# A change to a kernel

A Trainium2 kernel in Tile for eight cores. Each change is traced through the code before it is run; then its result is given, and at the end why.

## The inputs

From the reference program:

~~~python
kernel_name = 'mk_sandwich_d1_jaxref_r4_0585ee'
~~~

The reference program's inputs, by name, type and shape, before any split over the cores:

~~~text
L0_attn_x: bfloat16 [4, 1024, 256]
L0_attn_Wq: bfloat16 [256, 256]
L0_attn_bq: bfloat16 [256]
L0_attn_Wk: bfloat16 [256, 256]
L0_attn_bk: bfloat16 [256]
L0_attn_Wv: bfloat16 [256, 256]
L0_attn_bv: bfloat16 [256]
L0_attn_W1: bfloat16 [256, 256]
L0_attn_b1: bfloat16 [256]
L0_attn_W2: bfloat16 [1024, 256]
L0_attn_b2: bfloat16 [1024]
L0_attn_W3: bfloat16 [256, 1024]
L0_attn_b3: bfloat16 [256]
L0_ffn_Wq: bfloat16 [256, 256]
L0_ffn_Wk: bfloat16 [256, 256]
L0_ffn_Wv: bfloat16 [256, 256]
L0_ffn_Wo: bfloat16 [256, 256]
L0_ffn_g1: bfloat16 [256]
L0_ffn_b1: bfloat16 [256]
L0_ffn_g2: bfloat16 [256]
L0_ffn_b2: bfloat16 [256]
L0_ffn_Wg: bfloat16 [256, 8]
L0_ffn_W1: bfloat16 [8, 256, 128]
L0_ffn_W2: bfloat16 [8, 128, 256]
~~~

## The kernel

This version passes the check below. Parts that the changes do not touch are left out, as marked.

~~~python
import math
from contextlib import ExitStack
import concourse.bass as bass
from concourse import mybir
from concourse.kernels.custom_comms.operand import DstId, remote_transfer
from concourse.libnrt import (
    TRN2_NUM_CORES_PER_NODE,
    PhysicalAddress,
    get_dma_mask_from_physical,
    logical_to_physical_core_id,
)
from concourse.masks import make_identity
A = mybir.ActivationFunctionType
ALU = mybir.AluOpType
AX = mybir.AxisListType
F32 = mybir.dt.float32
BF = mybir.dt.bfloat16
NODE = TRN2_NUM_CORES_PER_NODE
EPS = 1e-5
LN_SCALE = 65536.0
def input_shard_spec():
    return {"L0_attn_x": ("core_a", None, None)}
# ... lines 23 to 40 left out
def kernel(tc, ins, outs):
    nc = tc.nc
    P = 128
    EN = mybir.EngineType
# ... lines 45 to 48 left out
    const = st.enter_context(tc.tile_pool(name="const", bufs=1))
    wk = st.enter_context(tc.tile_pool(name="wk", bufs=2))
    wb = st.enter_context(tc.tile_pool(name="wb", bufs=1))
    ptp = st.enter_context(tc.tile_pool(name="ptp", bufs=4))
    pss = st.enter_context(tc.tile_pool(name="pss", bufs=2, space=bass.MemoryType.PSUM))
    pso = st.enter_context(tc.tile_pool(name="pso", bufs=1, space=bass.MemoryType.PSUM))
    psg = st.enter_context(tc.tile_pool(name="psg", bufs=3, space=bass.MemoryType.PSUM))
    D, S, G, Y = nc.vector, nc.scalar, nc.gpsimd, nc.sync
    cols = [0]
    class T:
        @staticmethod
        def matmul(o, lhsT, rhs, **kw):
            n = 1
            for v in o.shape[1:]:
                n *= v
            cols[0] += n * lhsT.shape[0] // P
            return nc.tensor.matmul(o, lhsT=lhsT, rhs=rhs, **kw)
        @staticmethod
        def transpose(o, i, idn):
            cols[0] += i.shape[0]
            return nc.tensor.transpose(o, i, idn)
    st.enter_context(tc.manual_schedule())
    S.preload_act_table_set("natural_log_exp_and_others")
    X = ins["L0_attn_x"]
    NT = 1024
    xb = [const.tile([P, 8, 256], BF, name=f"x{b}") for b in range(2)]
    xo = [const.tile([P, 2, 256], BF, name=f"xo{b}") for b in range(2)]
    def load_x(b, h):
        Y.dma_start(
            out=xb[b][:, 4 * h : 4 * h + 4, :].rearrange("p (q t) d -> p q t d", t=2),
            in_=X[b, 512 * h : 512 * h + 512].rearrange("(q p t) d -> p q t d", p=P, t=2),
        )
    def wload(name, src, shape, eng=Y):
        t = const.tile(shape, BF, name=name)
        eng.dma_start(out=t[:], in_=src)
        return t
    def rows(k):
        return ins[k][:, :].rearrange("(o p) i -> p o i", p=P)
    ident = const.tile([P, P], BF, name="ident")
    make_identity(nc, ident[:])
    for t in range(4):
        Y.dma_start(
            out=xb[0][:, 2 * t : 2 * t + 2, :], in_=X[0, 256 * t : 256 * t + 256].rearrange("(p t) d -> p t d", t=2)
        )
    VEC = [
# ... lines 94 to 96 left out
    vrow = const.tile([24, P], BF, name="vrow")
# ... lines 98 to 107 left out
    w31 = wload("w31", rows("L0_attn_W3"), [P, 2, 1024])
    b3row = wload("b3row", ins["L0_attn_b3"][None, :], [1, 256])
    pid = nc.partition_id()
    quarter = pid % 4
    for b in range(2):
        Y.dma_start(
            out=xo[b][:], in_=X[b, bass.ds(quarter * 256, 256), :].rearrange("(p t) d -> p t d", t=2)
        )
    load_x(1, 0)
# ... lines 117 to 122 left out
    w1e = const.tile([P, 2, 8, 128], BF, name="w1e")
# ... lines 124 to 127 left out
    w2e = wload("w2e", ins["L0_ffn_W2"][:, :, :].rearrange("e p d -> p e d"), [P, 8, 256])
    ones = const.tile([P, 256], BF, name="ones")
    D.memset(ones[:], 1.0)
    epsb = const.tile([P, 3], F32, name="epsb")
    D.memset(epsb[:, 0:1], EPS)
    D.memset(epsb[:, 1:2], EPS * EPS)
    D.memset(epsb[:, 2:3], 0.5 * math.log(LN_SCALE))
    sel = const.tile([8, 8, P], BF, name="sel")
    D.tensor_copy(sel[:], ident[0:8, 0:8].unsqueeze(2).to_broadcast([8, 8, P]))
    identf = const.tile([P, P], F32, name="identf")
    D.tensor_copy(identf[:], ident[:])
    pmask = const.tile([P, 4], F32, name="pmask")
    D.tensor_reduce(
        out=pmask[:], in_=ident[:].rearrange("p (j e d) -> p e j d", e=4, d=16), axis=AX.XY, op=ALU.add
    )
    xna = [const.tile([P, 8, 258], BF, name=f"xna{b}") for b in range(2)]
    kt2 = [const.tile([P, 2, NT], BF, name=f"kt2_{b}") for b in range(2)]
    q2 = [const.tile([P, 2, 4, 256], BF, name=f"q2_{b}") for b in range(2)]
    va = [const.tile([P, 8, 16, 32], BF, name=f"va{b}") for b in range(2)]
    zr = [const.tile([P, 3, 2, 256], BF, name=f"zr{b}") for b in range(2)]
    zo = [const.tile([P, 2, 256], BF, name=f"zo{b}") for b in range(2)]
    gath = const.tile([P, 8, 2, 2, 256], BF, name="gath")
    u1 = [const.tile([P, 2, 256], F32, name=f"u1_{b}") for b in range(2)]
    nb1 = [const.tile([P, 2], F32, name=f"nb1_{b}") for b in range(2)]
    mx1 = [const.tile([P, 2], F32, name=f"mx1_{b}") for b in range(2)]
    rx1 = [const.tile([P, 2], F32, name=f"rx1_{b}") for b in range(2)]
    x2 = [const.tile([P, 2, 256], F32, name=f"x2_{b}") for b in range(2)]
    fin = [const.tile([P, 2, 256], BF, name=f"fin{b}") for b in range(2)]
    onT = [const.tile([P, 2, 256], BF, name=f"onT{b}") for b in range(2)]
    rd2 = [const.tile([P, 2, 16], F32, name=f"rd2_{b}") for b in range(2)]
    for b in range(2):
        D.memset(xna[b][:, :, 256:258], 1.0)
    def g_ps(shape, dt=F32):
        return psg.tile(shape, dt, name="g")
    def transp(dst, src, idn=None):
        T.transpose(dst, src, ident[:] if idn is None else idn)
    def rstd_of(dst, var, scale, bias_col):
        S.activation(dst, var, A.Ln, scale=scale, bias=epsb[:, bias_col : bias_col + 1])
        S.activation(dst, dst, A.Exp, scale=-0.5)
    def stats(src, mv):
        s6 = wk.tile([P, 6], F32, name="s6")
        D.bn_stats(s6[:], src)
        D.bn_aggr(mv, s6[:])
    def neg_prod(dst, a, b):
        D.scalar_tensor_tensor(out=dst, in0=a, scalar=-1.0, in1=b, op0=ALU.mult, op1=ALU.mult)
    def d_apply(dst, src, mean, rstd):
        D.tensor_scalar(out=dst, in0=src, scalar1=mean, scalar2=rstd, op0=ALU.subtract, op1=ALU.mult)
    W = {}
    vec = const.tile([P, 24], F32, name="vec")
    vecb = const.tile([P, 24], BF, name="vecb")
    def vcol(k, i):
        return vec[:, voff[k] + i : voff[k] + i + 1]
    def vcolb(k, i):
        return vecb[:, voff[k] + i : voff[k] + i + 1]
    def prep_vec():
        vps = g_ps([P, 24], BF)
        transp(vps[:], vrow[:], ident[0:24, 0:24])
        D.tensor_copy(vec[:], vps[:])
        D.tensor_copy(vecb[:], vps[:])
    def warm(n):
        ps = pso.tile([P, 256], F32, name="o")
        for _ in range(n):
            T.matmul(ps[:], lhsT=ones[:, 0:128], rhs=ones[:], start=True, stop=True)
    def warm_g(n):
        ps = g_ps([P, 256])
        while n > 0:
            w = min(n, 256)
            T.matmul(ps[:, 0:w], lhsT=ones[:, 0:128], rhs=ones[:, 0:w], start=True, stop=True)
            n -= w
    def copy_on(eng, dst, src):
        (S.copy if eng is S else D.tensor_copy)(dst, src)
    def wT_gen(name, blocks, shape, engs):
        dst = const.tile(shape, BF, name=name)
        W[name] = dst
        flat = dst[:].rearrange("p a b -> p (a b)")
        for n, s in enumerate(range(0, len(blocks), 4)):
            blk = blocks[s : s + 4]
            ps = pso.tile([P, 4 * P], BF, name="o") if n % 2 else g_ps([P, 4 * P], BF)
            for k, bl in enumerate(blk):
                transp(ps[:, k * P : k * P + P], bl)
            copy_on(engs[n % len(engs)], flat[:, s * P : (s + 4) * P], ps[:])
            yield
    def blk22(w):
        return [w[:, o, 128 * i : 128 * i + 128] for i in range(2) for o in range(2)]
    def prep_wc():
        wcT = const.tile([P, 2, 256], BF, name="wcT")
# ... lines 214 to 229 left out
        b1p = const.tile([P, 2], F32, name="b1p")
        D.tensor_tensor(
            out=b1p[:], in0=bps[:], in1=vec[:, voff["L0_attn_b1"] : voff["L0_attn_b1"] + 2], op=ALU.add
        )
        W["b1p"] = b1p
    def prep_mlp():
        yield from wT_gen("w1T", blk22(w11), [P, 2, 256], [D])
        prep_wc()
        yield
        yield from wT_gen(
            "w2T", [w21[:, o, 128 * i : 128 * i + 128] for i in range(2) for o in range(8)], [P, 2, 1024], [S]
        )
        yield from wT_gen(
            "w3T", [w31[:, o, 128 * i : 128 * i + 128] for i in range(8) for o in range(2)], [P, 8, 256], [D]
        )
    def prep_scale():
        for nm, w in (("wk", wkf), ("wq", wqf), ("wv", wvf)):
            s = wkf if nm == "wk" else const.tile([P, 2, 256], BF, name=nm + "s")
            for i in range(2):
                G.tensor_scalar(
                    out=s[:, i], in0=w[:, i], scalar1=vcol("L0_ffn_g1", i), scalar2=None, op0=ALU.mult
                )
            W[nm] = s
        W["w1s"], W["wgs"] = w1e, wg
    def prep_scale2():
        for i in range(2):
            G.tensor_scalar(
                out=W["wgs"][:, i], in0=wg[:, i], scalar1=vcol("L0_ffn_g2", i), scalar2=None, op0=ALU.mult
            )
            G.tensor_scalar(
                out=W["w1s"][:, i].rearrange("p e h -> p (e h)"), in0=w1e[:, i].rearrange("p e h -> p (e h)"),
                scalar1=vcol("L0_ffn_g2", i), scalar2=None, op0=ALU.mult,
            )
    def prep_ffn():
# ... lines 264 to 277 left out
        fb = const.tile([P, 12], F32, name="fb")
        D.tensor_copy(fb[:], bps[:])
        W["fb"] = fb
        cvb = const.tile([P, 2], BF, name="cvb")
# ... lines 282 to 288 left out
        rowb = const.tile([1, 264], BF, name="rowb")
        D.tensor_copy(rowb[:], rps[:])
        W["rowb"] = rowb
        yield
    def flag_of(val, n, lo, hi):
        ok = wk.tile([P, n], BF, name="fok")
        ok2 = wk.tile([P, n], BF, name="fok2")
        D.tensor_scalar(out=ok[:], in0=val, scalar1=lo, scalar2=None, op0=ALU.is_ge)
        D.tensor_scalar(out=ok2[:], in0=val, scalar1=hi, scalar2=None, op0=ALU.is_le)
        D.tensor_tensor(out=ok[:], in0=ok[:], in1=ok2[:], op=ALU.mult)
        yield
        fps = g_ps([1, n])
        T.matmul(fps[:], lhsT=ones[:, 0:1], rhs=ok[:], start=True, stop=True)
        fs = wk.tile([1, 1], F32, name="fs")
        D.reduce_sum(fs[:], fps[:], axis=AX.X)
        fi = wk.tile([1, 1], mybir.dt.int32, name="fi")
        D.tensor_scalar(out=fi[:], in0=fs[:], scalar1=128.0 * n - 0.5, scalar2=None, op0=ALU.is_lt)
        yield fi
    def load_flag(fi):
        return nc.values_load(
            fi[0:1, 0:1], engines=(EN.PE, EN.Activation, EN.DVE), min_val=0, max_val=1,
            skip_runtime_bounds_check_because="a comparison result is 0 or 1",
        )
    L = [dict(), dict()]
    def l1_init(b):
        d = L[b]
        d["mv"] = wk.tile([P, 8, 2], F32, name="mvx")
        d["rs"] = wk.tile([P, 8], F32, name="rsx")
        d["nb"] = wk.tile([P, 8], F32, name="nbx")
        d["s8"] = wk.tile([P, 8, 6], F32, name="s8x")
    def l1_stats(b, t0, t1):
        d = L[b]
        for t in range(t0, t1):
            D.bn_stats(d["s8"][:, t], xb[b][:, t])
        for t in range(t0, t1):
            D.bn_aggr(d["mv"][:, t], d["s8"][:, t])
    def l1_rstd(b, h):
        d, sl = L[b], slice(4 * h, 4 * h + 4)
        rstd_of(d["rs"][:, sl], d["mv"][:, sl, 1], 1.0, 0)
    def l1_nb(b, h):
        d, sl = L[b], slice(4 * h, 4 * h + 4)
        neg_prod(d["nb"][:, sl], d["mv"][:, sl, 0], d["rs"][:, sl])
    def l1_apply(b, t, eng):
        d = L[b]
        if eng is S:
            S.activation(
                xna[b][:, t, 0:256], xb[b][:, t], A.Identity, scale=d["rs"][:, t : t + 1], bias=d["nb"][:, t : t + 1]
            )
        elif eng is G:
            G.tensor_scalar(
                out=xna[b][:, t, 0:256], in0=xb[b][:, t], scalar1=d["mv"][:, t, 0:1], scalar2=d["rs"][:, t : t + 1],
                op0=ALU.subtract, op1=ALU.mult,
            )
        else:
            d_apply(xna[b][:, t, 0:256], xb[b][:, t], d["mv"][:, t, 0:1], d["rs"][:, t : t + 1])
    def l1_xT(b, h, engs):
        d = L[b]
        if h == 0:
            d["xnT"] = wb.tile([P, 2, NT], BF, name="xnT")
        for i in range(2):
            ps = g_ps([P, 512], BF)
            for t in range(4):
                transp(ps[:, t * P : t * P + P], xna[b][:, 4 * h + t, 128 * i : 128 * i + 128])
            copy_on(engs[i], d["xnT"][:, i, 512 * h : 512 * h + 512], ps[:])
    def l1_kmm(b, n, engs, hot=True):
        d = L[b]
        if n == 0:
            d["kT"] = wk.tile([P, 2, NT], BF, name="kT")
            d["ksq"] = wb.tile([P, 2, NT], BF, name="ksq")
        sl = slice(512 * n, 512 * n + 512)
        if hot:
            kp = pss.tile([P, 2, 512], F32, name="s")
            kps = [kp[:, 0], kp[:, 1]]
        else:
            kps = [g_ps([P, 512])[:] for _ in range(2)]
        for o in range(2):
# ... lines 365 to 369 left out
        for o in range(2):
            if engs[o] is D:
                D.tensor_scalar(
                    out=d["kT"][:, o, sl], in0=kps[o], scalar1=vcol("L0_attn_bk", o), scalar2=None, op0=ALU.add
                )
            else:
                S.activation(d["kT"][:, o, sl], kps[o], A.Identity, bias=vcol("L0_attn_bk", o))
    def l1_ksq(b, o, eng, c0=0, c1=1024):
        d = L[b]
        dst, src = d["ksq"][:, o, c0:c1], d["kT"][:, o, c0:c1]
        if eng is D:
            D.tensor_tensor(out=dst, in0=src, in1=src, op=ALU.mult)
        else:
            S.activation(dst, src, A.Square)
    def l1_q(b, sq):
        d = L[b]
        qps = g_ps([P, 2, 256])
        for o in range(2):
            for i in range(2):
                T.matmul(
                    qps[:, o], lhsT=W["wqT"][:, i, 128 * o : 128 * o + 128],
                    rhs=d["xnT"][:, i, bass.ds(quarter * 256, 256)], start=i == 0, stop=i == 1,
                )
        d["qf"] = qf = wk.tile([P, 2, 256], BF, name="qf")
        d["qsq"] = qsq = wb.tile([P, 2, 256], BF, name="qsq")
        for o in range(2):
            D.tensor_scalar(
                out=qf[:, o], in0=qps[:, o], scalar1=vcol("L0_attn_bq", o), scalar2=None, op0=ALU.add
            )
        if sq is S:
# ... lines 400 to 402 left out
    def l1_qnorm(b):
# ... lines 404 to 407 left out
        nq = wb.tile([P, 256], F32, name="nq")
        D.tensor_scalar(out=nq[:], in0=nps[:], scalar1=1e-24, scalar2=None, op0=ALU.max)
        yield
        S.activation(nq[:], nq[:], A.Ln, scale=LN_SCALE)
        rq = wb.tile([P, 256], BF, name="rq")
        S.activation(rq[:], nq[:], A.Exp, scale=-0.5, bias=epsb[:, 2:3])
        yield
        d["qh"] = qh = wk.tile([P, 2, 256], BF, name="qh")
# ... lines 416 to 418 left out
    def l1_knorm(b):
# ... lines 420 to 427 left out
        d["rk"] = rk = wk.tile([P, 8], F32, name="rk")
        D.tensor_scalar(out=rk[:], in0=nkp[:], scalar1=1e-24, scalar2=None, op0=ALU.max)
# ... lines 430 to 433 left out
    def l1_s(b, hot):
        d = L[b]
        kT, qh, rk = d["kT"], d["qh"], d["rk"]
        pt = wb.tile([P, 8, 256], BF, name="pt1")
        d["den"] = den = wk.tile([P, 2], F32, name="den1")
        d["xaT"] = xaT = wb.tile([P, 2, 256], BF, name="xaT")
        n = 4 if hot else 2
        def s_mm(k0):
            sps = pss.tile([P, 4, 256], F32, name="s") if hot else g_ps([P, 2, 256])
            for t in range(n):
                kt = k0 + t
                for o in range(2):
                    T.matmul(
                        sps[:, t], lhsT=kT[:, o, 128 * kt : 128 * kt + 128], rhs=qh[:, o],
                        start=o == 0, stop=o == 1,
                    )
            return sps
        def exps(sps, k0):
            for t in range(n):
                S.activation(pt[:, k0 + t], sps[:, t], A.Exp, scale=rk[:, k0 + t : k0 + t + 1])
        def pv(acc, qt, kts):
            for kt in kts:
                T.matmul(
                    acc[:], lhsT=pt[:, kt, 128 * qt : 128 * qt + 128], rhs=xna[b][:, kt, 0:257],
                    start=kt == 0, stop=kt == 7,
                )
        xa = wk.tile([P, 2, 256], BF, name="xa")
        rd = wk.tile([P, 2], F32, name="rd")
        def norm(acc, qt, eng):
            D.tensor_copy(den[:, qt : qt + 1], acc[:, 256:257])
            D.reciprocal(rd[:, qt : qt + 1], den[:, qt : qt + 1])
            if eng is S:
                S.activation(xa[:, qt], acc[:, 0:256], A.Copy, scale=rd[:, qt : qt + 1])
            else:
                D.tensor_scalar(
                    out=xa[:, qt], in0=acc[:, 0:256], scalar1=rd[:, qt : qt + 1], scalar2=None, op0=ALU.mult
                )
# ... lines 471 to 498 left out
        for qt in range(2):
# ... lines 500 to 504 left out
    def l1_safe(b):
        d = L[b]
        kT, qh, rk, xaT = d["kT"], d["qh"], d["rk"], d["xaT"]
        for qt in range(2):
            sq = wb.tile([P, NT], F32, name="ksq")
            for kt in range(8):
# ... lines 511 to 516 left out
                ss = wk.tile([P, P], F32, name="ss")
# ... lines 518 to 521 left out
            nm = wk.tile([P, 2], F32, name="nm")
            D.reduce_max(nm[:, 0:1], sq[:], axis=AX.X)
            D.tensor_scalar(out=nm[:, 1:2], in0=nm[:, 0:1], scalar1=-1.0, scalar2=None, op0=ALU.mult)
            pq = wb.tile([P, NT], BF, name="pt1")
            S.activation(pq[:], sq[:], A.Exp, bias=nm[:, 1:2])
            acc = g_ps([P, 257])
            for kt in range(8):
                pp = g_ps([P, P], BF)
                transp(pp[:], pq[:, 128 * kt : 128 * kt + 128])
                pts = wk.tile([P, P], BF, name="pts")
                D.tensor_copy(pts[:], pp[:])
                T.matmul(acc[:], lhsT=pts[:], rhs=xna[b][:, kt, 0:257], start=kt == 0, stop=kt == 7)
            rd = wk.tile([P, 1], F32, name="rds")
            D.reciprocal(rd[:], acc[:, 256:257])
            xa = wk.tile([P, 256], BF, name="xas")
# ... lines 537 to 541 left out
    def l1_mlp(b, hot, guard):
# ... lines 543 to 547 left out
        h1 = wb.tile([P, 2, 256], BF, name="h1")
# ... lines 549 to 573 left out
        h2 = wb.tile([P, 8, 256], BF, name="h2")
# ... lines 575 to 593 left out
        z = wb.tile([P, 2, 256], BF, name="z")
        mv = wk.tile([P, 2, 2], F32, name="mvy")
        mv1 = wk.tile([P, 2, 2], F32, name="mv1")
        rs = wk.tile([P, 3, 2], F32, name="rsy")
        ys = [g_ps([P, 256]) for _ in range(2)]
        for qt in range(2):
# ... lines 600 to 613 left out
        s6 = [wk.tile([P, 6], F32, name="s6") for _ in range(2)]
        for qt in range(2):
# ... lines 616 to 620 left out
        for qt in range(2):
# ... lines 622 to 629 left out
        for qt in range(2):
# ... lines 631 to 639 left out
    def l1_x2(b, eng):
        for qt in range(2):
            eng.tensor_scalar(
                out=x2[b][:, qt], in0=u1[b][:, qt], scalar1=mx1[b][:, qt : qt + 1], scalar2=rx1[b][:, qt : qt + 1],
                op0=ALU.subtract, op1=ALU.mult,
            )
    def drain(g):
        for _ in g:
            pass
    def proj_own(b, hot):
        zs = zo[b]
        for t in range(2):
# ... lines 652 to 661 left out
            for e in (0, 2):
# ... lines 663 to 666 left out
                )
            copy_on(S if hot and t == 0 else D, kt2[b][:, t, 0:256], kps[:])
            if t == 0:
                yield
                proj_v(b, 0, zs[:])
            yield
    def proj_v(b, s, zs):
        vps_ = g_ps([P, 2, 256])
        for k in range(2):
            for i in range(2):
                T.matmul(
                    vps_[:, k], lhsT=zs[:, i, 128 * k : 128 * k + 128], rhs=W["wv"][:, i], start=i == 0, stop=i == 1
                )
        D.tensor_copy(
            va[b][:, 2 * s : 2 * s + 2, :, 0:16], vps_[:].rearrange("p k (h d) -> p k h d", d=16)
        )
    def proj_slot(b, s):
        zs = zr[b][:, s - 1]
        kps = g_ps([P, 2, 256])
        for t in range(2):
            for i in range(2):
                T.matmul(
                    kps[:, t], lhsT=W["wk"][:, i, 128 * t : 128 * t + 128], rhs=zs[:, i], start=i == 0, stop=i == 1
                )
        D.tensor_copy(kt2[b][:, :, 256 * s : 256 * s + 256], kps[:])
        yield
        proj_v(b, s, zs)
        yield
    class Unit:
        def __init__(self, b, q0, nq, g, kts, first, last, part=None):
            self.b, self.q0, self.nq, self.g, self.kts = b, q0, nq, g, kts
            self.nk = len(kts)
            self.first, self.last, self.part = first, last, part
    def head_of(g, c):
        return 8 * (g // 2) + 4 * (c // 2) + 2 * (g % 2) + c % 2
    o_cur = {}
    o_part = {}
    def u_s(u):
        t, j = u.g // 2, 2 * (u.g % 2)
        u.sps = pss.tile([P, 2, u.nk, 2, u.nq], F32, name="s")
        for k, kt in enumerate(u.kts):
            for i in range(2):
                r = 64 * i
                T.matmul(
                    u.sps[:, i, k], lhsT=kt2[u.b][r : r + 64, t, 128 * kt : 128 * kt + 128],
                    rhs=q2[u.b][r : r + 64, t, j : j + 2, u.q0 : u.q0 + u.nq], start=True, stop=True,
                )
    def u_exp(u):
        u.pt = ptp.tile([P, 2, u.nk, 2, u.nq], BF, name="pt")
        S.activation(u.pt[:], u.sps[:], A.Exp, scale=0.25)
    def u_pv(u):
        if u.first:
            o_cur[0] = pso.tile([P, u.nq], F32, name="o")
        ops = o_cur[0]
        for k, kt in enumerate(u.kts):
            for c in range(4):
                T.matmul(
                    ops[32 * c : 32 * c + 32, :], lhsT=va[u.b][:, kt, head_of(u.g, c)], rhs=u.pt[:, c // 2, k, c % 2],
                    start=u.first and k == 0, stop=u.last and k == u.nk - 1,
                )
    def finish_group(u):
        nt = u.nq // P
        t0 = u.q0 // P
        if u.part == 0:
            op = const.tile([P, u.nq], F32, name=f"opart{u.g}")
            o_part[u.g] = op
            D.tensor_copy(op[:], o_cur[0][:])
            yield
            return
        osb = wk.tile([P, u.nq], F32, name="osb")
        if u.part == 1:
            D.tensor_tensor(out=osb[:], in0=o_cur[0][:], in1=o_part[u.g][:], op=ALU.add)
        else:
            D.tensor_copy(osb[:], o_cur[0][:])
        yield
        tp = g_ps([P, nt, P])
        for j in range(nt):
            transp(tp[:, j], osb[:, 128 * j : 128 * j + 128], identf[:])
        v = tp[:].rearrange("p j (c k) -> p j c k", k=32)
        rd = rd2[u.b][:, t0 : t0 + nt, 4 * u.g : 4 * u.g + 4]
        D.reciprocal(rd, v[:, :, :, 16])
        for i in range(2):
            h = 16 * head_of(u.g, 2 * i)
            D.tensor_tensor(
                out=onT[u.b][:, t0 : t0 + nt, h : h + 32].rearrange("p j (c k) -> p j c k", k=16),
                in0=v[:, :, 2 * i : 2 * i + 2, 0:16],
                in1=rd[:, :, 2 * i : 2 * i + 2].unsqueeze(3).to_broadcast([P, nt, 2, 16]), op=ALU.mult,
            )
        yield
    def attn_safe(b, q0, nq):
        for qt in range(q0 // P, (q0 + nq) // P):
            for h in range(16):
                t, r, e = h // 8, 64 * (h % 8 // 4), h % 4
                sps = pss.tile([P, 2, 512], F32, name="s")
                for n in range(2):
                    T.matmul(
                        sps[:, n], lhsT=q2[b][r : r + 64, t, e, 128 * qt : 128 * qt + 128],
                        rhs=kt2[b][r : r + 64, t, 512 * n : 512 * n + 512], start=True, stop=True,
                    )
                nm = wk.tile([P, 2], F32, name="nm")
                D.tensor_reduce(out=nm[:, 0:1], in_=sps[:], axis=AX.XY, op=ALU.max)
                D.tensor_scalar(out=nm[:, 1:2], in0=nm[:, 0:1], scalar1=-0.25, scalar2=None, op0=ALU.mult)
                pq = ptp.tile([P, NT], BF, name="pt")
                dn = wk.tile([P, 2], F32, name="dn")
                S.activation(
                    pq[:], sps[:].rearrange("p a b -> p (a b)"), A.Exp, scale=0.25, bias=nm[:, 1:2],
                    accum_out=dn[:, 0:1],
                )
                D.reciprocal(dn[:, 1:2], dn[:, 0:1])
                tp = g_ps([P, 8, P], BF)
                for kt in range(8):
                    transp(tp[:, kt], pq[:, 128 * kt : 128 * kt + 128])
                pts = ptp.tile([P, 8, P], BF, name="pt")
                D.tensor_copy(pts[:], tp[:])
                ops = g_ps([P, 16])
                for kt in range(8):
                    T.matmul(ops[:], lhsT=pts[:, kt], rhs=va[b][:, kt, h, 0:16], start=kt == 0, stop=kt == 7)
                D.tensor_scalar(
                    out=onT[b][:, qt, 16 * h : 16 * h + 16], in0=ops[:], scalar1=dn[:, 1:2], scalar2=None,
                    op0=ALU.mult,
                )
    def tail(b, q0, nq, hot):
        nt, t0 = nq // P, q0 // P
        ops = g_ps([P, 2, nq], BF)
        for j in range(nt):
            for i in range(2):
                transp(ops[:, i, 128 * j : 128 * j + 128], onT[b][:, t0 + j, 128 * i : 128 * i + 128])
        onF = wk.tile([P, 2, nq], BF, name="onF")
        D.tensor_copy(onF[:], ops[:])
        yield
        r1 = wk.tile([P, nt, 256], F32, name="r1")
        mv = wk.tile([P, nt, 2], F32, name="mvt")
        rs = wk.tile([P, nt], F32, name="rst")
        for j in range(nt):
            wps = g_ps([P, 256])
            T.matmul(wps[:], lhsT=ones[0:1, 0:128], rhs=W["rowb"][:, 0:256], start=True, stop=False)
            for i in range(2):
                T.matmul(wps[:], lhsT=onF[:, i, 128 * j : 128 * j + 128], rhs=wof[:, i], start=False, stop=i == 1)
            D.tensor_tensor(out=r1[:, j], in0=wps[:], in1=x2[b][:, t0 + j], op=ALU.add)
            stats(r1[:, j], mv[:, j])
            if not hot:
                yield
        rstd_of(rs[:], mv[:, :, 1], 1.0, 0)
        yield
        z2 = wk.tile([P, nt, 256], BF, name="z2")
# ... lines 812 to 815 left out
        for j in range(nt):
            for i in range(2):
                transp(zps[:, i, 128 * j : 128 * j + 128], z2[:, j, 128 * i : 128 * i + 128])
        z2T = wk.tile([P, 2, nq], BF, name="z2T")
        D.tensor_copy(z2T[:], zps[:])
        yield
        gps = g_ps([P, nt, 8])
        for j in range(nt):
            T.matmul(gps[:, j], lhsT=ones[0:1, 0:128], rhs=W["rowb"][:, 256:264], start=True, stop=False)
            for i in range(2):
                T.matmul(
                    gps[:, j], lhsT=z2T[:, i, 128 * j : 128 * j + 128], rhs=W["wgs"][:, i], start=False, stop=i == 1
                )
        gt = wk.tile([P, nt, 8], F32, name="gt")
        D.tensor_copy(gt[:], gps[:])
        m8 = wk.tile([P, nt, 8], F32, name="m8")
        for j in range(nt):
            D.max(m8[:, j], gt[:, j])
        ge = wk.tile([P, nt, 8], F32, name="ge")
        D.tensor_tensor(out=ge[:], in0=gt[:], in1=m8[:, :, 0:1].to_broadcast([P, nt, 8]), op=ALU.subtract)
        yield
        S.activation(ge[:], ge[:], A.Exp)
        mk = wk.tile([P, nt, 8], F32, name="mk")
        D.tensor_tensor(out=mk[:], in0=gt[:], in1=m8[:, :, 1:2].to_broadcast([P, nt, 8]), op=ALU.is_ge)
        hrs = []
        def h_mm(e2):
# ... lines 842 to 845 left out
            hr = wb.tile([P, 2, nq], BF, name=f"hr{e2}")
            for k in range(2):
                e = 2 * e2 + k
                if hot:
                    S.activation(hr[:, k], hp[:, k], A.Relu, bias=W["fb"][:, 4 + e : 5 + e])
                else:
                    D.tensor_scalar(
                        out=hr[:, k], in0=hp[:, k], scalar1=W["fb"][:, 4 + e : 5 + e], scalar2=0.0,
                        op0=ALU.add, op1=ALU.max,
                    )
            hrs.append(hr)
        h_mm(0)
        yield
        gsum = wk.tile([P, nt], F32, name="gsum")
        D.tensor_tensor(out=ge[:], in0=ge[:], in1=mk[:], op=ALU.mult)
        D.reduce_sum(gsum[:], ge[:], axis=AX.X)
        D.reciprocal(gsum[:], gsum[:])
        cw = wk.tile([P, nt, 8], BF, name="cw")
        D.tensor_tensor(out=cw[:], in0=ge[:], in1=gsum[:].unsqueeze(2).to_broadcast([P, nt, 8]), op=ALU.mult)
        h_mm(1)
        yield
        cps = g_ps([8, nq], BF)
        for j in range(nt):
            transp(cps[:, 128 * j : 128 * j + 128], cw[:, j])
        cwT = wk.tile([8, nq], BF, name="cwT")
        D.tensor_copy(cwT[:], cps[:])
# ... lines 872 to 875 left out
        hw = wb.tile([P, 8, nq], BF, name="h2")
        for e2 in range(4):
            bc = g_ps([P, 2, nq])
            for k in range(2):
                T.matmul(bc[:, k], lhsT=sel[:, 2 * e2 + k], rhs=cwT[:], start=True, stop=True)
            D.tensor_tensor(out=hw[:, 2 * e2 : 2 * e2 + 2], in0=bc[:], in1=hrs[e2][:], op=ALU.mult)
            yield
        mv2 = wk.tile([P, nt, 2], F32, name="mv2")
        rs2 = wk.tile([P, nt], F32, name="rs2")
        r2 = wk.tile([P, nt, 256], F32, name="r2")
        for j in range(nt):
            mps = g_ps([P, 256])
            for e in range(8):
                T.matmul(mps[:], lhsT=hw[:, e, 128 * j : 128 * j + 128], rhs=w2e[:, e], start=e == 0, stop=e == 7)
                if e == 3 and not hot:
                    yield
            D.tensor_tensor(out=r2[:, j], in0=mps[:], in1=r1[:, j], op=ALU.add)
            stats(r2[:, j], mv2[:, j])
            yield
        rstd_of(rs2[:], mv2[:, :, 1], 1.0, 0)
        yield
        nb = wk.tile([P, nt], F32, name="nbt")
        neg_prod(nb[:], mv2[:, :, 0], rs2[:])
        D.tensor_tensor(out=nb[:], in0=nb[:], in1=nb1[b][:, t0 : t0 + nt], op=ALU.add)
        t2 = r2
        for j in range(nt):
            D.scalar_tensor_tensor(
                out=t2[:, j], in0=r2[:, j], scalar=rs2[:, j : j + 1], in1=u1[b][:, t0 + j], op0=ALU.mult, op1=ALU.add
            )
            D.tensor_scalar(
                out=fin[b][:, t0 + j], in0=t2[:, j], scalar1=nb[:, j : j + 1], scalar2=None, op0=ALU.add
            )
        yield
    def flag2(chunks):
        res = []
        for key, (b, q0, nq) in chunks:
            nt, t0 = nq // P, q0 // P
            for f in flag_of(rd2[b][:, t0 : t0 + nt].rearrange("p a b -> p (a b)"), 16 * nt, 1e-17, 1e17):
                if f is not None:
                    FL[key] = f
                yield
    FL = {}
    def guard2(flag, chunks):
        f = load_flag(flag)
        with tc.If(f == 1, preferred_fallthrough_block=False):
            for b, q0, nq in chunks:
                attn_safe(b, q0, nq)
                drain(tail(b, q0, nq, True))
    def step(gens, n=1):
        r = None
        for _ in range(n):
            while gens:
                try:
                    r = next(gens[0])
                    break
                except StopIteration:
                    gens.pop(0)
        return r
    with tc.collective(
        replica_groups=[list(range(8))], shared_outs=[zr[0][:], zr[1][:], gath[:]], sems=5
    ) as cc:
        def exchange(b):
            for arm in tc.SwitchCoreId([EN.Pool], n=n_arms):
                rank, peers, root, rm = plans[arm.node_id_4 & 1][arm.pa.phys]
                tr = []
                for s, pd, m in peers:
                    pa = PhysicalAddress.from_phys(pd)
                    tr.append(
                        remote_transfer(
                            dst_ids=[DstId(rid=pa.rid, pnc=pa.pnc)], dma_engine_mask=m,
# ... lines 946 to 949 left out
            cc.wait_inc(cc.sems[b], 15, acquire=[zr[b][:]])
        def gather(k, parts):
            for arm in tc.SwitchCoreId([EN.Pool, EN.SP], n=n_arms):
                table = plans[arm.node_id_4 & 1]
                rank, peers, root, rm = table[arm.pa.phys]
                pa = PhysicalAddress.from_phys(root)
                for b, t0, t1 in parts:
                    cc.remote_dma_fused(
                        [
                            remote_transfer(
                                dst_ids=[DstId(rid=pa.rid, pnc=pa.pnc)], dma_engine_mask=rm,
                                remote_sem=cc.sems[k].sem, src=fin[b][:, t0:t1], dst=gath[:, rank, b, t0:t1],
                            )
                        ]
                    )
                if rank == 0:
                    base = arm.pa.phys // 8 * 8
                    tot = sum(bin(table[c][3]).count("1") for c in range(base, base + 8)) * len(parts)
                    cc.wait_inc(cc.sems[k], tot, acquire=[gath[:, :, b, t0:t1] for b, t0, t1 in parts])
                    for b, t0, t1 in parts:
                        for aa in range(2):
                            Y.dma_start(
                                out=out[2 * aa + b].rearrange("(r p t) d -> p r t d", r=4, t=2)[:, :, t0:t1],
                                in_=gath[:, 4 * aa : 4 * aa + 4, b, t0:t1],
                            )
        l1_init(0)
# ... lines 976 to 996 left out
        for b in range(2):
            G.memset(va[b][:, :, :, 16:32], 1.0)
        l1_q(0, D)
        l1_kmm(0, 1, (S, S))
# ... lines 1001 to 1008 left out
        step(pm, 5)
        sa = [l1_s(0, True)]
        drain(l1_knorm(0))
        step(sa)
# ... lines 1013 to 1029 left out
        l1_nb(1, 0)
        ma = [l1_mlp(0, True, True)]
        step(ma, 1)
        for t in range(4):
            l1_apply(1, t, S if t % 2 else G)
        step(ma, 2)
        l1_stats(1, 4, 6)
# ... lines 1037 to 1043 left out
            l1_apply(1, t, G)
        l1_kmm(1, 0, (S, S))
        step(ma, 1)
        warm(10)
        step(ma, 1)
        warm(4)
        l1_xT(1, 1, (S, S))
        l1_kmm(1, 1, (S, S))
        step(ma, 9)
        warm(4)
        exchange(0)
        l1_x2(0, G)
        prep_scale2()
        units = [Unit(0, 0, 256, g, (k,), k == 0, k == 1, 0) for g in range(4) for k in range(2)]
        units += [Unit(0, 0, 256, g, (k,), k == 2, k == 7, 1) for g in range(4) for k in range(2, 8)]
        units += [
            Unit(1, q0, 128, g, (2 * j, 2 * j + 1), j == 0, j == 3)
            for q0 in (0, 128) for g in range(4) for j in range(4)
        ]
        po = [proj_own(0, True)]
        step(po, 1)
        done = [-1]
        done = [-1]
        def b_chain():
            l1_q(1, D)
            yield
            qn, kn = l1_qnorm(1), l1_knorm(1)
            next(qn)
            l1_ksq(1, 0, D)
            yield "L"
            next(qn)
# ... lines 1075 to 1080 left out
            yield
            yield from l1_s(1, False)
            yield from l1_mlp(1, False, True)
            exchange(1)
            l1_x2(1, G)
            yield from proj_own(1, False)
            done[0] = 0
            for s in range(1, 4):
                yield
                yield from proj_slot(1, s)
                done[0] = s
        urgent = []
        fill = [b_chain()]
        u_s(units[0])
        u_s(units[1])
        u_exp(units[0])
        while po:
            step(po)
        warm_g(1024)
        aproj = [proj_slot(0, s) for s in range(1, 4)]
        for n, u in enumerate(units):
            if n + 1 < len(units):
                u_exp(units[n + 1])
            if n + 2 < len(units):
                nu = units[n + 2]
                while nu.b == 1 and done[0] < nu.kts[-1] // 2:
                    step(fill)
                u_s(nu)
            u_pv(u)
            step(urgent)
            if u.last:
                urgent.append(finish_group(u))
                step(urgent)
            if n == 32:
                fill.append(tail(0, 0, 256, False))
            if n == 49:
                def rest():
                    yield from tail(1, 0, 128, False)
                    yield from flag2([("a", (0, 0, 256)), ("b", (1, 0, 128))])
                fill.append(rest())
            cols[0] = 0
            if aproj and n >= 2:
                step(aproj, 2 if n % 2 else 1)
            elif step(fill) == "L":
                step(fill)
            if n < 60 and cols[0] < 448:
                warm_g(448 - cols[0])
        while urgent:
            step(urgent)
        while fill:
            step(fill)
        guard2(FL["a"], [(0, 0, 256)])
        guard2(FL["b"], [(1, 0, 128)])
        gather(2, [(0, 0, 2), (1, 0, 1)])
        fin_t = [tail(1, 128, 128, True)]
        fl3 = [flag2([("c", (1, 128, 128))])]
        step(fin_t, 4)
        step(fl3, 4)
        while fin_t:
            step(fin_t)
        guard2(FL["c"], [(1, 128, 128)])
        gather(3, [(1, 1, 2)])
    st.close()
~~~

## The check

Each version is built for the chip and then run in the instruction-level simulator with its race detector on. The run must end, and the outputs must be finite and agree with the reference within bounds. A version can fail by a data race, a semaphore race, a deadlock, NaN or inf, wrong values, a read of memory that it has not written, or a refusal by the build. The simulator fills memory that was never written with NaN and refuses most reads of bytes that still belong to an earlier tile. Tile gives a tile its slot at its first write; tiles of one tag take their slots in the order in which the code first writes them, while other ready work may be reordered; a deadlock over slots is found when the kernel is built.

## Change 1, to the kernel above

~~~diff
--- before.py
+++ after.py
@@ -140,6 +140,8 @@
     D.tensor_reduce(
         out=pmask[:], in_=ident[:].rearrange("p (j e d) -> p e j d", e=4, d=16), axis=AX.XY, op=ALU.add
     )
+    hmask = const.tile([P, 2], F32, name="hmask")
+    D.tensor_reduce(out=hmask[:], in_=ident[:].rearrange("p (r f) -> p r f", r=2), axis=AX.X, op=ALU.add)
     xna = [const.tile([P, 8, 258], BF, name=f"xna{b}") for b in range(2)]
     kt2 = [const.tile([P, 2, NT], BF, name=f"kt2_{b}") for b in range(2)]
     q2 = [const.tile([P, 2, 4, 256], BF, name=f"q2_{b}") for b in range(2)]
@@ -304,9 +306,9 @@
         fi = wk.tile([1, 1], mybir.dt.int32, name="fi")
         D.tensor_scalar(out=fi[:], in0=fs[:], scalar1=128.0 * n - 0.5, scalar2=None, op0=ALU.is_lt)
         yield fi
-    def load_flag(fi):
+    def load_flag(fi, extra=()):
         return nc.values_load(
-            fi[0:1, 0:1], engines=(EN.PE, EN.Activation, EN.DVE), min_val=0, max_val=1,
+            fi[0:1, 0:1], engines=(EN.PE, EN.Activation, EN.DVE) + extra, min_val=0, max_val=1,
             skip_runtime_bounds_check_because="a comparison result is 0 or 1",
         )
     L = [dict(), dict()]
@@ -754,37 +756,52 @@
             )
         yield
     def attn_safe(b, q0, nq):
-        for qt in range(q0 // P, (q0 + nq) // P):
-            for h in range(16):
-                t, r, e = h // 8, 64 * (h % 8 // 4), h % 4
-                sps = pss.tile([P, 2, 512], F32, name="s")
-                for n in range(2):
-                    T.matmul(
-                        sps[:, n], lhsT=q2[b][r : r + 64, t, e, 128 * qt : 128 * qt + 128],
-                        rhs=kt2[b][r : r + 64, t, 512 * n : 512 * n + 512], start=True, stop=True,
-                    )
-                nm = wk.tile([P, 2], F32, name="nm")
-                D.tensor_reduce(out=nm[:, 0:1], in_=sps[:], axis=AX.XY, op=ALU.max)
-                D.tensor_scalar(out=nm[:, 1:2], in0=nm[:, 0:1], scalar1=-0.25, scalar2=None, op0=ALU.mult)
-                pq = ptp.tile([P, NT], BF, name="pt")
-                dn = wk.tile([P, 2], F32, name="dn")
-                S.activation(
-                    pq[:], sps[:].rearrange("p a b -> p (a b)"), A.Exp, scale=0.25, bias=nm[:, 1:2],
-                    accum_out=dn[:, 0:1],
-                )
-                D.reciprocal(dn[:, 1:2], dn[:, 0:1])
-                tp = g_ps([P, 8, P], BF)
-                for kt in range(8):
-                    transp(tp[:, kt], pq[:, 128 * kt : 128 * kt + 128])
-                pts = ptp.tile([P, 8, P], BF, name="pt")
-                D.tensor_copy(pts[:], tp[:])
-                ops = g_ps([P, 16])
-                for kt in range(8):
-                    T.matmul(ops[:], lhsT=pts[:, kt], rhs=va[b][:, kt, h, 0:16], start=kt == 0, stop=kt == 7)
-                D.tensor_scalar(
-                    out=onT[b][:, qt, 16 * h : 16 * h + 16], in0=ops[:], scalar1=dn[:, 1:2], scalar2=None,
-                    op0=ALU.mult,
-                )
+        buf = wb.tile([P, 8, 256], BF, name="pt1")
+        pq = buf[:, 0:4].rearrange("p a b -> p (a b)")
+        pts = buf[:, 4:8].rearrange("p a (c d) -> p (a c) d", d=P)
+        with tc.For_i(0, 4) as e:
+            for qt in range(q0 // P, (q0 + nq) // P):
+                for t in range(2):
+                    for r in range(2):
+                        qm = wk.tile([P, 1, P], BF, name="qm")
+                        D.tensor_scalar(
+                            out=qm[:], in0=q2[b][:, t, bass.ds(e, 1), 128 * qt : 128 * qt + 128],
+                            scalar1=hmask[:, r : r + 1], scalar2=None, op0=ALU.mult,
+                        )
+                        sps = [g_ps([P, 512]) for _ in range(2)]
+                        nm = wk.tile([P, 4], F32, name="nm")
+                        for n in range(2):
+                            T.matmul(
+                                sps[n][:], lhsT=qm[:, 0], rhs=kt2[b][:, t, 512 * n : 512 * n + 512],
+                                start=True, stop=True,
+                            )
+                            D.reduce_max(nm[:, n : n + 1], sps[n][:], axis=AX.X)
+                        D.reduce_max(nm[:, 2:3], nm[:, 0:2], axis=AX.X)
+                        D.tensor_scalar(
+                            out=nm[:, 3:4], in0=nm[:, 2:3], scalar1=-0.25, scalar2=None, op0=ALU.mult
+                        )
+                        dn = wk.tile([P, 4], F32, name="dn")
+                        for n in range(2):
+                            S.activation(
+                                pq[:, 512 * n : 512 * n + 512], sps[n][:], A.Exp, scale=0.25, bias=nm[:, 3:4],
+                                accum_out=dn[:, n : n + 1],
+                            )
+                        D.reduce_sum(dn[:, 2:3], dn[:, 0:2], axis=AX.X)
+                        D.reciprocal(dn[:, 3:4], dn[:, 2:3])
+                        tp = g_ps([P, 8, P], BF)
+                        for kt in range(8):
+                            transp(tp[:, kt], pq[:, 128 * kt : 128 * kt + 128])
+                        D.tensor_copy(pts, tp[:])
+                        ops = g_ps([P, 1, 16])
+                        for kt in range(8):
+                            T.matmul(
+                                ops[:], lhsT=pts[:, kt], rhs=va[b][:, kt, bass.ds(e + (8 * t + 4 * r), 1), 0:16],
+                                start=kt == 0, stop=kt == 7,
+                            )
+                        D.tensor_scalar(
+                            out=onT[b][:, qt].rearrange("p (h d) -> p h d", d=16)[:, bass.ds(e + (8 * t + 4 * r), 1)],
+                            in0=ops[:], scalar1=dn[:, 3:4], scalar2=None, op0=ALU.mult,
+                        )
     def tail(b, q0, nq, hot):
         nt, t0 = nq // P, q0 // P
         ops = g_ps([P, 2, nq], BF)
@@ -906,21 +923,23 @@
                 out=fin[b][:, t0 + j], in0=t2[:, j], scalar1=nb[:, j : j + 1], scalar2=None, op0=ALU.add
             )
         yield
-    def flag2(chunks):
-        res = []
-        for key, (b, q0, nq) in chunks:
-            nt, t0 = nq // P, q0 // P
-            for f in flag_of(rd2[b][:, t0 : t0 + nt].rearrange("p a b -> p (a b)"), 16 * nt, 1e-17, 1e17):
-                if f is not None:
-                    FL[key] = f
-                yield
+    def flag2(key, b, q0, nq):
+        nt, t0 = nq // P, q0 // P
+        for f in flag_of(rd2[b][:, t0 : t0 + nt].rearrange("p a b -> p (a b)"), 16 * nt, 1e-17, 1e17):
+            FL[key] = f
+            yield
     FL = {}
-    def guard2(flag, chunks):
-        f = load_flag(flag)
+    def guard2(key, b, q0, nq, redo):
+        f = load_flag(FL[key], (EN.Pool, EN.SP))
         with tc.If(f == 1, preferred_fallthrough_block=False):
-            for b, q0, nq in chunks:
-                attn_safe(b, q0, nq)
+            attn_safe(b, q0, nq)
+            if redo:
                 drain(tail(b, q0, nq, True))
+    def guarded_tail(key, b, q0, nq):
+        yield from flag2(key, b, q0, nq)
+        guard2(key, b, q0, nq, False)
+        yield
+        yield from tail(b, q0, nq, False)
     def step(gens, n=1):
         r = None
         for _ in range(n):
@@ -1056,7 +1075,7 @@
         prep_scale2()
         units = [Unit(0, 0, 256, g, (k,), k == 0, k == 1, 0) for g in range(4) for k in range(2)]
         units += [Unit(0, 0, 256, g, (k,), k == 2, k == 7, 1) for g in range(4) for k in range(2, 8)]
-        units += [
+        units_b = [
             Unit(1, q0, 128, g, (2 * j, 2 * j + 1), j == 0, j == 3)
             for q0 in (0, 128) for g in range(4) for j in range(4)
         ]
@@ -1098,46 +1117,55 @@
             step(po)
         warm_g(1024)
         aproj = [proj_slot(0, s) for s in range(1, 4)]
-        for n, u in enumerate(units):
-            if n + 1 < len(units):
-                u_exp(units[n + 1])
-            if n + 2 < len(units):
-                nu = units[n + 2]
-                while nu.b == 1 and done[0] < nu.kts[-1] // 2:
+        def attend(us, hook):
+            for n, u in enumerate(us):
+                if n + 1 < len(us):
+                    u_exp(us[n + 1])
+                if n + 2 < len(us):
+                    nu = us[n + 2]
+                    while nu.b == 1 and done[0] < nu.kts[-1] // 2:
+                        step(fill)
+                    u_s(nu)
+                u_pv(u)
+                step(urgent)
+                if u.last:
+                    urgent.append(finish_group(u))
+                    step(urgent)
+                hook(n)
+                cols[0] = 0
+                if aproj and n >= 2:
+                    step(aproj, 2 if n % 2 else 1)
+                elif step(fill) == "L":
                     step(fill)
-                u_s(nu)
-            u_pv(u)
-            step(urgent)
-            if u.last:
-                urgent.append(finish_group(u))
+                if cols[0] < 448:
+                    warm_g(448 - cols[0])
+            while urgent:
                 step(urgent)
-            if n == 32:
-                fill.append(tail(0, 0, 256, False))
-            if n == 49:
-                def rest():
-                    yield from tail(1, 0, 128, False)
-                    yield from flag2([("a", (0, 0, 256)), ("b", (1, 0, 128))])
-                fill.append(rest())
-            cols[0] = 0
-            if aproj and n >= 2:
-                step(aproj, 2 if n % 2 else 1)
-            elif step(fill) == "L":
-                step(fill)
-            if n < 60 and cols[0] < 448:
-                warm_g(448 - cols[0])
-        while urgent:
-            step(urgent)
-        while fill:
+        attend(units, lambda n: None)
+        ta = [guarded_tail("a", 0, 0, 256)]
+        while done[0] < 0:
             step(fill)
-        guard2(FL["a"], [(0, 0, 256)])
-        guard2(FL["b"], [(1, 0, 128)])
-        gather(2, [(0, 0, 2), (1, 0, 1)])
+            step(ta)
+        fill += ta
+        def b0_rest():
+            yield from guarded_tail("b", 1, 0, 128)
+            gather(2, [(0, 0, 2), (1, 0, 1)])
+        def hook(n):
+            if n == 16:
+                fill.append(b0_rest())
+        u_s(units_b[0])
+        u_s(units_b[1])
+        u_exp(units_b[0])
+        attend(units_b, hook)
         fin_t = [tail(1, 128, 128, True)]
-        fl3 = [flag2([("c", (1, 128, 128))])]
+        fl3 = [flag2("c", 1, 128, 128)]
         step(fin_t, 4)
         step(fl3, 4)
         while fin_t:
             step(fin_t)
-        guard2(FL["c"], [(1, 128, 128)])
+            step(fill)
+        while fill:
+            step(fill)
+        guard2("c", 1, 128, 128, True)
         gather(3, [(1, 1, 2)])
     st.close()
~~~

### Trace

**Step 1, the diff in order.**
- `hmask`: a new const tile [128, 2] F32, reduced on VectorE from `ident`.
- `load_flag`: takes extra engines; the guards pass Pool and SP.
- `attn_safe`: a `For_i` over e. It leaves tags `s` (pss) and `pt` (ptp), and uses `pt1` (wb, 1 slot), `qm`, `nm` and `dn` (wk, 2 slots), and `g` (psg, 3 slots).
- `flag2`, `guard2`, `guarded_tail`: one chunk each; the flag now comes before the tail.
- `units` is split into `units` (b=0, 32 units) and `units_b` (b=1, 32 units).
- The unit loop becomes `attend`, called twice. Between the calls stand a loop on `done[0]`, three direct calls on `units_b`, and `b0_rest` with gather 2.
- The end interleaves `fin_t` with `fill`.

**Step 2, `hmask`.** `ident[:].rearrange("p (r f) -> p r f", r=2)` is [128, 2, 64]. The sum over f is 1 at r = p // 64 and 0 elsewhere. The output [128, 2] matches, both operands are in SBUF, and `make_identity` has already written `ident`.

**Step 3, does the masked product equal the old half-array product?** `qm` is `q2[b][:, t, e]` times `hmask[:, r]`, contracted over 128 partitions with `kt2[b][:, t, 512n : 512n+512]`. The rows of the other half contribute 0 times a finite key. The head index e + 8t + 4r agrees with the old h: for h = 13, t = 1, r = 64, e = 1, and 1 + 8 + 4 = 13. Each score tile is 512 fp32, exactly one bank. The row maximum takes both halves through `nm[:, 0:2]`, and the two `accum_out` columns are summed before `D.reciprocal(dn[:, 3:4], dn[:, 2:3])`. The arithmetic agrees.

**Step 4, operands inside `attn_safe`.** `buf` holds 8 × 256 bf16. `pq` takes the first 1024 elements; `pts` takes the last 1024 as [8, 128]. They do not overlap. `tp` is 8 × 128 bf16 = 2 KiB, one bank. `tensor_copy` from PSUM to SBUF is legal on VectorE, and Pool receives only the flag and no PSUM operand. Two score tiles plus `tp` fit three `g` slots when nobody else holds one.

**Step 5, flags.** `flag_of` yields None, then `fi`. `FL[key] = f` stores None first and `fi` second, and `guard2` follows the second resume, so it reads `fi`. `step(fl3, 4)` also ends with `fi` in `FL["c"]`.

**Step 6, how far does `fill` advance in the first `attend`?** At n = 0 and 1 the test `aproj and n >= 2` is false, so each takes one `fill` step. `b_chain` first yields after `l1_q`, then yields "L" at n = 1, which brings one extra step. `aproj` has 3 × 2 yields: n = 2, 3, 4, 5 consume 1 + 2 + 1 + 2 = 6, and n = 6 only removes the exhausted generator. From n = 7 to 31 there are 26 `fill` steps, since `b_chain` yields "L" again at n = 7. The total is 29 resumes of `b_chain`.

**Step 7, does any wait on `done` act there?** The guard is `while nu.b == 1 and done[0] < nu.kts[-1] // 2`. Every unit in `units` has b = 0, so it never acts. Before the change, the joined list made n = 30 wait for `done[0] >= 0` and n = 31 wait for `done[0] >= 1`, the latter because that unit's kts are (2, 3) and 3 // 2 = 1.

**Step 8, what replaces those two waits?** Only `while done[0] < 0:`, which leaves at the first value 0. Then come:
`u_s(units_b[0])`
`u_s(units_b[1])`
Neither passes the guard inside `attend`. `units_b[0]` has kts (0, 1), columns 0 to 255 of `kt2[1]`, written by `proj_own(1, False)` through `kt2[b][:, t, 0:256]`. `units_b[1]` has q0 = 0, g = 0, j = 1, so kts (2, 3). Its matmuls read `kt2[1][r : r + 64, 0, 256:384]` and `384:512`.

**Step 9, who writes columns 256 to 511?** `proj_slot(1, 1)`, through `kt2[b][:, :, 256 * s : 256 * s + 256]` with s = 1. In `b_chain`, `done[0] = 0` is followed by a `yield` at s = 1, so the step that sets 0 stops before `proj_slot(1, 1)` is entered. With `done[0]` equal to 0 the read in `u_s(units_b[1])` is traced before its only printed writer. Tile derives dependencies from traced order, so the later write becomes a write after a read; it cannot supply the data. No printed line fills `kt2` beforehand.

**Step 10, could `done[0]` already be 1 or more?** That needs `b_chain` to reach `done[0] = 0` within about 26 resumes, leaving three for slot 1. Parts of `b_chain`, `l1_s`, `l1_mlp` and `proj_own` are left out, so the exact count cannot be formed. Printed lines do bear on it. `ma` is stepped 1, 2, 1, 1 and 9 times, up to about fourteen stages for the MLP alone. `proj_own` has a yield per t and another at t = 0, three in all. `l1_s` with n = 2 needs four pairs of key tiles plus its ending, and the front has at least four yields. The sum lies near 28, so stopping at exactly 0 is likely.

**Step 11, later units.** Inside the second `attend`, n = 0 forces `done[0] >= 2` for kts (4, 5), and n = 1 forces 3. These reads are covered; only the directly called second unit is not.

**Step 12, single slots during interleaving.** In the loop on `done[0]`, `ta` reaches `guard2("a")` on its third step while `b_chain` may still be in the MLP. `tail` shares `h2` with it, and the guard needs `g` slots. At the end, `fin_t` and the tail in `b0_rest` both write `hr0`, with one slot in wb. If the later tail's `hr0` write precedes the earlier tail's read on VectorE, a slot cycle is possible. The phase depends on left-out yields, so this remains a second risk.

**Step 13, gather 2 inside `fill`.** It sends `fin[0][:, 0:2]` and `fin[1][:, 0:1]`; `tail(1, 128, 128)` writes `fin[1][:, 1]`, which is disjoint. Rank 0's wait needs only the other cores' sends, which do not depend on it.

**Step 14, weighing.** The strongest finding is the unguarded `u_s(units_b[1])`, reading key columns 256 to 511 of `kt2[1]` while the loop before it guarantees only slot 0. The slot cycle on `hr0` or `h2` ranks second and would show at the build. The forecast is a read of memory that was never written, unless hidden yields carry `b_chain` past slot 1 in time.

Verdict before the run: it reads memory that it has not written, or goes out of bounds (chance of passing: 24 in 100).

### Result

The version read memory that it had not written, or went out of bounds.

~~~text
concourse.bass_interp.WorkerFailure: Worker process crashed during simulation: 1 (exit code 1), 2 (exit code 1), 3 (exit code 1), 4 (exit code 1), 5 (exit code 1), 6 (exit code 1), 7 (exit code 1), 8 (exit code 1)
Worker 1 raised RuntimeError: Attempt to read data for sbuf tensor kt2_1_198 (id: 35) accessed memory that's uninitialized
(The other workers' errors are in this exception's `raised`, and on stderr.)
~~~

## Trying a fix

Steps 8 and 9 found this fault: the uninitialized `kt2_1` of worker 1's message is `kt2[1]`, whose columns 256 to 511 `u_s(units_b[1])` reads before `proj_slot(1, 1)` writes them. The errors of workers 2 to 8 are not printed. The second direct call needs `done[0]` at least 1.

~~~diff
--- before.py
+++ after.py
@@ -1155,4 +1155,6 @@
                 fill.append(b0_rest())
         u_s(units_b[0])
+        while done[0] < units_b[1].kts[-1] // 2:
+            step(fill)
         u_s(units_b[1])
         u_exp(units_b[0])
~~~

The new loop runs `b_chain`, first in `fill`, until slot 1 of `kt2[1]` is written; slots 2 and 3 stay covered inside `attend`. No tile is added, and by its first unit's own wait `attend` reaches the same point of `b_chain` as before. The failed version was built, so a slot cycle is unlikely. A race or wrong values in the new guards or interleaved tails could have been hidden, since the simulation stopped early. Chance of passing: 77 in 100.

The patched version passed the check.

The run confirms that the wait before `u_s(units_b[1])` cures the uninitialized read, and the build found no slot cycle; the patched version was not run on a chip. Beyond the slot 0 that is already there, the wait asks for slot 1 alone, as kts (2, 3) requires. The printed lines show no second place to mend: `units_b[0]` needs slot 0 alone, and the guard in `attend` covers the later units.

## Why change 1 failed

The rule comes from the code: a unit with b = 1 may be issued only when `done[0]` has reached `kts[-1] // 2`, which is 3 // 2 = 1 for kts (2, 3). The passing kernel held all units in one list, so that test stood before every b = 1 unit. The change issued two of them outside it.

A chip would be harmed too: by the traced order the matmul comes before its data, so it would use whatever SBUF held.

The trace in hindsight. Steps 8 and 9 decided it. Step 10 was an estimate over left-out yields, and its "at least four yields" for the front goes one beyond the three printed in `b_chain`; the failing run settles that `b_chain` had not finished slot 1 before the read.

Step 3 holds: `qm` is the masked query, and contracting it with `kt2` over all 128 partitions gives the old half-array product.

Step 12's slot cycle on `hr0` or `h2` rested on left-out yields. The failing version was built and reached simulation, so no such cycle stopped it. The patched version keeps the same shared tags and passes; its new loop only takes the steps of `b_chain` up to the end of slot 1 before `u_s(units_b[1])` instead of after it. Step 13's gather is likewise unchanged there.

One clause of step 13 is false: rank 0's total does not count only the other cores' sends. `tot` sums the masks of all eight cores from `base`, so it includes rank 0's own send, which is issued just above in the same arm. The step's conclusion is not harmed by this. Step 1's clause that the flag now comes before the tail holds for chunks "a" and "b" only: for "c", `step(fin_t, 4)` still precedes `step(fl3, 4)`, and `guard2("c", 1, 128, 128, True)` follows the tail.

To carry over. When a loop that guards each item by a progress counter is split, and the first items are issued by hand before the new loop, work out the count that each of those items needs and compare it with what the waits before that item guarantee.
